# A change to a kernel

A Trainium2 kernel in Tile for eight cores. Each change is traced through the code before it is run; then its result is given, and at the end why.

## The inputs

From the reference program:

~~~python
kernel_name = 'mk_adj_resnorm_d4_adj_r2_f2ff0d'
~~~

The reference program's inputs, by name, type and shape, before any split over the cores:

~~~text
x: bfloat16 [8, 1024, 128]
adj: bfloat16 [1024, 1024]
L0_gnn_Wg0: bfloat16 [128, 128]
L0_gnn_bg0: bfloat16 [128]
L0_gnn_Wg1: bfloat16 [128, 128]
L0_gnn_bg1: bfloat16 [128]
L0_gnn_Wih: bfloat16 [4, 512, 128]
L0_gnn_Whh: bfloat16 [4, 512, 128]
L0_gnn_bih: bfloat16 [4, 512]
L0_gnn_bhh: bfloat16 [4, 512]
L1_gnn_w1_loop: bfloat16 [128, 128]
L1_gnn_w1_neigh: bfloat16 [128, 128]
L1_gnn_b1: bfloat16 [128]
L1_gnn_w2_loop: bfloat16 [128, 128]
L1_gnn_w2_neigh: bfloat16 [128, 128]
L1_gnn_b2: bfloat16 [128]
L2_gnn_W1: bfloat16 [256, 128]
L2_gnn_b1: bfloat16 [256]
L2_gnn_g1: bfloat16 [256]
L2_gnn_be1: bfloat16 [256]
L2_gnn_W2: bfloat16 [128, 256]
L2_gnn_b2: bfloat16 [128]
L2_gnn_g2: bfloat16 [128]
L2_gnn_be2: bfloat16 [128]
L3_gnn_W: bfloat16 [128, 128]
L3_gnn_a: bfloat16 [256, 1]
~~~

## The kernel

This version passes the check below.

~~~python
import numpy as np
from concourse import bass, mybir
from concourse.masks import make_identity
BF = mybir.dt.bfloat16
F32 = mybir.dt.float32
AF = mybir.ActivationFunctionType
OP = mybir.AluOpType
AX = mybir.AxisListType
ET = mybir.EngineType
RG = [list(range(8))]
EPS = 1e-5
def input_shard_spec():
    return {"x": (("core_a", "core_b", "hbm"), None, None)}
def kernel(tc, ins, outs):
    nc = tc.nc
    out = outs[0]
    V, S, G, T = nc.vector, nc.scalar, nc.gpsimd, nc.tensor
    def mm(o, l, r, start, stop):
        T.matmul(o, lhsT=l, rhs=r, start=start, stop=stop, skip_group_check=True)
    with tc.sbuf_pool(name="const", bufs=1) as cp, tc.sbuf_pool(name="work", bufs=2) as wp, tc.psum_pool(name="ps", bufs=8) as pp, tc.manual_schedule(engines={ET.PE, ET.Activation, ET.DVE}):
        def ps(shape, dtype=F32):
            return pp.tile(shape, dtype, tag="b", name="bank")
        def pair():
            return [ps([128, 4, 128]), ps([128, 4, 128])]
        ident = cp.tile([128, 128], BF, name="ident")
        make_identity(nc, ident[:])
        x_tok = cp.tile([128, 8, 128], BF, name="x_tok")
        nc.sync.dma_start(out=x_tok[:], in_=ins["x"][0].rearrange("(p k) d -> p k d", k=8))
        wg0 = cp.tile([128, 128], BF, name="wg0")
        S.dma_start(out=wg0[:], in_=ins["L0_gnn_Wg0"][:, :])
        bgr = cp.tile([1, 2, 128], BF, name="bgr")
        S.dma_start(out=bgr[:, 0, :], in_=ins["L0_gnn_bg0"][:].rearrange("(o h) -> o h", o=1))
        adj = cp.tile([128, 8, 1024], BF, name="adj")
        adj_v = ins["adj"][:, :].rearrange("(p k) s -> p k s", k=8)
        for k in range(8):
            nc.sync.dma_start(out=adj[:, k, :], in_=adj_v[:, k, :])
        S.dma_start(out=bgr[:, 1, :], in_=ins["L0_gnn_bg1"][:].rearrange("(o h) -> o h", o=1))
        wg1 = cp.tile([128, 128], BF, name="wg1")
        S.dma_start(out=wg1[:], in_=ins["L0_gnn_Wg1"][:, :])
        wih = cp.tile([128, 16, 128], BF, name="wih", tag="wih")
        nc.sync.dma_start(out=wih[:], in_=ins["L0_gnn_Wih"].rearrange("p (g h) d -> h (p g) d", h=128))
        whh = cp.tile([128, 12, 128], BF, name="whh")
        nc.sync.dma_start(out=whh[:], in_=ins["L0_gnn_Whh"][1:4].rearrange("p (g h) d -> h (p g) d", h=128))
        brow = cp.tile([128, 2048], BF, name="brow")
        G.memset(brow[:].bitcast(F32), 0.0)
        nc.sync.dma_start(out=brow[0:1, :], in_=ins["L0_gnn_bih"].rearrange("p (o g) -> o (p g)", o=1))
        nc.sync.dma_start(out=brow[1:2, :], in_=ins["L0_gnn_bhh"].rearrange("p (o g) -> o (p g)", o=1))
        w1l = cp.tile([128, 128], BF, name="w1l")
        w1n = cp.tile([128, 128], BF, name="w1n")
        w2l = cp.tile([128, 128], BF, name="w2l")
        w2n = cp.tile([128, 128], BF, name="w2n")
        w1r = cp.tile([128, 2, 128], BF, name="w1r")
        w2r = cp.tile([128, 256], BF, name="w2r")
        wx = cp.tile([128, 128], BF, name="wx")
        nc.sync.dma_start(out=w1l[:], in_=ins["L1_gnn_w1_loop"][:, :])
        nc.sync.dma_start(out=w1n[:], in_=ins["L1_gnn_w1_neigh"][:, :])
        nc.sync.dma_start(out=w2l[:], in_=ins["L1_gnn_w2_loop"][:, :])
        nc.sync.dma_start(out=w2n[:], in_=ins["L1_gnn_w2_neigh"][:, :])
        nc.sync.dma_start(out=w1r[:], in_=ins["L2_gnn_W1"].rearrange("(t h) d -> h t d", h=128))
        nc.sync.dma_start(out=w2r[:], in_=ins["L2_gnn_W2"][:, :])
        nc.sync.dma_start(out=wx[:], in_=ins["L3_gnn_W"][:, :])
        vrow = cp.tile([10, 128], BF, name="vrow")
        nc.sync.dma_start(out=vrow[0:1, :], in_=ins["L1_gnn_b1"].rearrange("(o h) -> o h", o=1))
        nc.sync.dma_start(out=vrow[1:2, :], in_=ins["L1_gnn_b2"].rearrange("(o h) -> o h", o=1))
        nc.sync.dma_start(out=vrow[2:4, :], in_=ins["L2_gnn_g1"].rearrange("(o h) -> o h", o=2))
        nc.sync.dma_start(out=vrow[4:6, :], in_=ins["L2_gnn_be1"].rearrange("(o h) -> o h", o=2))
        nc.sync.dma_start(out=vrow[6:7, :], in_=ins["L2_gnn_g2"].rearrange("(o h) -> o h", o=1))
        nc.sync.dma_start(out=vrow[7:8, :], in_=ins["L2_gnn_be2"].rearrange("(o h) -> o h", o=1))
        nc.sync.dma_start(out=vrow[8:10, :], in_=ins["L3_gnn_a"].rearrange("(o h) z -> o (h z)", o=2))
        w6 = np.zeros((8, 6, 4), np.float32)
        for i, (c, w) in enumerate([(0, 0.5), (1, 1.0), (0, 1 / 1024), (2, 0.5), (3, 1.0), (2, 1 / 1024)]):
            w6[:, i, c] = w / 8
        sel1 = cp.tile([48, 4], F32, name="sel1")
        sel1_d = nc.inline_tensor(w6.reshape(48, 4))
        nc.sync.dma_start(out=sel1[:], in_=sel1_d[:, :])
        w2 = np.tile(np.eye(2, dtype=np.float32) / 8, (8, 1))
        sel2 = cp.tile([16, 2], F32, name="sel2")
        sel2_d = nc.inline_tensor(w2)
        nc.sync.dma_start(out=sel2[:], in_=sel2_d[:, :])
        onesm = cp.tile([128, 512], BF, name="onesm")
        V.memset(onesm[:], 1.0)
        negm = cp.tile([128, 128], BF, name="negm")
        V.memset(negm[:], -1.0)
        epsc = cp.tile([128, 2], F32, name="epsc")
        V.memset(epsc[:, 0:1], EPS)
        V.memset(epsc[:, 1:2], 4 * EPS)
        cent = cp.tile([128, 128], BF, name="cent")
        V.tensor_scalar(out=cent[:], in0=ident[:], scalar1=-1.0 / 128, scalar2=None, op0=OP.add)
        ident3 = cp.tile([128, 128], BF, name="ident3")
        V.tensor_scalar(out=ident3[:], in0=ident[:], scalar1=3.0, scalar2=None, op0=OP.mult)
        cent4 = cp.tile([128, 4, 128], BF, name="cent4")
        for i in range(4):
            V.tensor_copy(out=cent4[:, i, :], in_=cent[:])
        identf = cp.tile([128, 128], F32, name="identf")
        V.tensor_copy(out=identf[:], in_=ident[:])
        def evac(dst0, src0, dst1, src1):
            V.tensor_copy(out=dst0, in_=src0)
            S.activation(out=dst1, in_=src1, func=AF.Identity)
        dinvd = cp.tile([128, 1], F32, name="dinvd")
        V.memset(dinvd[:], 1.0)
        def preload(func, t):
            S.activation(out=t[:], in_=t[:], func=func, scale=0.0)
        def warm(n):
            w_ps = ps([128, 512])
            for i in range(n):
                mm(w_ps[:], ident[:], onesm[:], True, True)
        def transpose_half(src, h):
            t_ps = ps([128, 4, 128], BF)
            for k in range(4):
                T.transpose(out=t_ps[:, k, :], in_=src[:, 4 * h + k, :], identity=ident[:])
            return t_ps
        def transpose_tok(src, name, e0=None):
            t = wp.tile([128, 8, 128], BF, name=name, tag="tT")
            p0, p1 = transpose_half(src, 0), transpose_half(src, 1)
            evac(t[:, 0:4, :], p0[:], t[:, 4:8, :], p1[:])
            return t
        xT = cp.tile([128, 8, 128], BF, name="xT")
        warm(8)
        p0, p1 = transpose_half(x_tok, 0), transpose_half(x_tok, 1)
        evac(xT[:, 0:4, :], p0[:], xT[:, 4:8, :], p1[:])
        bg4 = cp.tile([1, 2, 4, 128], BF, name="bg4")
        for i in range(2):
            V.tensor_copy(out=bg4[:, i], in_=bgr[:, i:i + 1, :].broadcast_to([1, 4, 128]))
        def dense_mm(srcT, w, brow_ap):
            z_ps = pair()
            if brow_ap is not None:
                for c in range(2):
                    mm(z_ps[c][:], onesm[0:1, 0:128], brow_ap, True, False)
            for k in range(8):
                mm(z_ps[k // 4][:, k % 4, :], srcT[:, k, :], w[:], brow_ap is None and k % 4 == 0, k % 4 == 3)
            return z_ps
        def evac_pair(z_ps, name, tag):
            z = wp.tile([128, 8, 128], BF, name=name, tag=tag)
            evac(z[:, 0:4, :], z_ps[0][:], z[:, 4:8, :], z_ps[1][:])
            return z
        adjT = cp.tile([128, 8, 1024], BF, name="adjT")
        adj_s = adj[:].rearrange("p k (q s) -> p k s q", s=8)
        def adj_tr(k):
            a_ps = ps([128, 8, 128], BF)
            for s in range(8):
                T.transpose(out=a_ps[:, s, :], in_=adj_s[:, k, s, :], identity=ident[:])
            dst = adjT[:, :, k * 128:(k + 1) * 128]
            if k % 2 == 0:
                V.tensor_copy(out=dst, in_=a_ps[:])
            else:
                S.activation(out=dst, in_=a_ps[:], func=AF.Identity)
        def adj_part(h_ps, z, c, ss, first=None, last=None):
            for s in ss:
                mm(h_ps[c][:], z[:, s, :], adjT[:, s, c * 512:(c + 1) * 512], s == first, s == last)
        def relu_evac(h_ps, dst, bias=None):
            if bias is None:
                V.tensor_scalar(out=dst[:, 0:4, :], in0=h_ps[0][:], scalar1=0.0, scalar2=None, op0=OP.max)
                S.activation(out=dst[:, 4:8, :], in_=h_ps[1][:], func=AF.Relu)
            else:
                V.tensor_scalar(out=dst[:, 0:4, :], in0=h_ps[0][:], scalar1=bias, scalar2=0.0, op0=OP.add, op1=OP.max)
                S.activation(out=dst[:, 4:8, :], in_=h_ps[1][:], func=AF.Relu, bias=bias)
        z0_ps = dense_mm(xT, wg0, bg4[:, 0])
        z0 = evac_pair(z0_ps, "z0", "z")
        for k in range(5):
            adj_tr(k)
        h1_ps = pair()
        adj_part(h1_ps, z0, 0, range(0, 4), 0)
        adj_tr(5)
        adj_part(h1_ps, z0, 0, range(4, 8), None, 7)
        adj_tr(6)
        adj_tr(7)
        adj_part(h1_ps, z0, 1, range(8), 0, 7)
        h1 = wp.tile([128, 8, 128], BF, name="h1", tag="h")
        relu_evac(h1_ps, h1)
        z1_ps = dense_mm(h1, wg1, bg4[:, 1])
        z1 = evac_pair(z1_ps, "z1", "z")
        wihT = cp.tile([128, 16, 128], BF, name="wihT")
        whhT = cp.tile([128, 12, 128], BF, name="whhT")
        def tr_blocks(dst, src, lo, hi):
            t_ps = ps([128, 8, 128], BF)
            for j in range(lo, hi):
                T.transpose(out=t_ps[:, j - lo, :], in_=src[:, j, :], identity=ident[:])
            return lambda: V.tensor_copy(out=dst[:, lo:hi, :], in_=t_ps[:, 0:hi - lo, :])
        maskT = cp.tile([128, 8, 1024], BF, name="maskT")
        def masks(ks):
            for k in ks:
                V.tensor_scalar(out=maskT[:, k, :], in0=adjT[:, k, :], scalar1=0.0, scalar2=None, op0=OP.not_equal)
        e0 = tr_blocks(wihT, wih, 0, 8)
        h2_ps = pair()
        adj_part(h2_ps, z1, 0, range(0, 4), 0)
        adj_part(h2_ps, z1, 1, range(0, 4), 0)
        e1 = tr_blocks(wihT, wih, 8, 16)
        adj_part(h2_ps, z1, 0, range(4, 8), None, 7)
        adj_part(h2_ps, z1, 1, range(4, 8), None, 7)
        e0()
        e1()
        masks(range(4))
        hT = cp.tile([128, 1024], BF, name="hT")
        hT_pk = hT[:].rearrange("h (p k) -> h k p", k=8)
        V.tensor_scalar(out=hT_pk[:, 0:4, :], in0=h2_ps[0][:], scalar1=0.0, scalar2=None, op0=OP.max)
        S.activation(out=hT_pk[:, 4:8, :], in_=h2_ps[1][:], func=AF.Relu)
        e2 = tr_blocks(whhT, whh, 0, 8)
        e3 = tr_blocks(whhT, whh, 8, 12)
        e2()
        e3()
        rsum = cp.tile([128, 8], F32, name="rsum")
        csum = cp.tile([128, 8], F32, name="csum")
        def pool_sum(src, dst):
            a = cp.tile([128, 8, 512], F32, name="sumA", tag="att")
            b = cp.tile([128, 8, 256], F32, name="sumB", tag="mn")
            G.tensor_tensor(out=a[:], in0=src[:, :, 0:512], in1=src[:, :, 512:1024], op=OP.add)
            cur, oth, n = a, b, 512
            while n > 1:
                n //= 2
                o = oth[:, :, 0:n] if n > 1 else dst[:].unsqueeze(2)
                G.tensor_tensor(out=o, in0=cur[:, :, 0:n], in1=cur[:, :, n:2 * n], op=OP.add)
                cur, oth = oth, cur
        pool_sum(adj, rsum)
        pool_sum(adjT, csum)
        dgt = wp.tile([128, 8, 128], F32, name="dgt", tag="f4", bufs=1)
        for k in range(8):
            G.tensor_tensor(out=dgt[:, k, :], in0=adjT[:, k, k * 128:(k + 1) * 128], in1=ident[:], op=OP.mult)
        GI, GF, GG, GO = 0, 1, 2, 3
        def windows(hf, p):
            if p == 3:
                return (0, 170) if hf == 0 else (510, 171)
            return hf * 512, 512 // p
        def xview(hf, p, s):
            base, N = windows(hf, p)
            start = base + s
            return hT[:, start:start + p * (N - 1) + 1:p], N
        def part_x(hf, p, s):
            xin, N = xview(hf, p, s)
            if p == 1:
                t = {g: ps([128, 512]) for g in (GI, GG, GO)}
                dst = {g: t[g][:] for g in t}
                first = (GI, GG, GO)
            else:
                t = [ps([128, 2, 256]), ps([128, 2, 256])]
                dst = {g: t[g // 2][:, g % 2, 0:N] for g in range(4) if s or g != GF}
                first = (GI, GG)
            for g in dst:
                b = (p - 1) * 4 + g
                mm(dst[g], brow[:, b * 128:(b + 1) * 128], onesm[:, 0:N], g in first, False)
            for g in dst:
                b = (p - 1) * 4 + g
                mm(dst[g], wihT[:, b, :], xin, False, s == 0)
            return t, dst
        state = {}
        def gates(hf, p, s, xt):
            t, dst = xt
            tg = "ab"[hf]
            xin, N = xview(hf, p, s)
            if s > 0:
                h_old = state[hf][1]
                for g in range(4):
                    b = (p - 2) * 4 + g
                    mm(dst[g], whhT[:, b, :], h_old, False, True)
            W = 512 if p == 1 else 256
            sfx = ("1" if p == 1 else "") + tg
            nb = 1 if p == 1 else 2
            sg = wp.tile([128, 2, W], BF, name="sg" + sfx, bufs=nb)
            so = wp.tile([128, W], BF, name="so" + sfx, bufs=nb)
            gg = wp.tile([128, W], BF, name="gg" + sfx, bufs=nb)
            if s > 0:
                S.activation(out=sg[:, :, 0:N], in_=t[0][:, :, 0:N], func=AF.Sigmoid)
            else:
                S.activation(out=sg[:, 0, 0:N], in_=dst[GI], func=AF.Sigmoid)
            S.activation(out=gg[:, 0:N], in_=dst[GG], func=AF.Tanh)
            S.activation(out=so[:, 0:N], in_=dst[GO], func=AF.Sigmoid)
            c = wp.tile([128, W], BF, name="c" + sfx, bufs=nb)
            if s == 0:
                V.tensor_tensor(out=c[:, 0:N], in0=sg[:, 0, 0:N], in1=gg[:, 0:N], op=OP.mult)
            else:
                t1 = wp.tile([128, W], BF, name="t1" + sfx, bufs=nb)
                t2 = wp.tile([128, W], BF, name="t2" + sfx, bufs=nb)
                V.tensor_tensor(out=t1[:, 0:N], in0=sg[:, 1, 0:N], in1=state[hf][0], op=OP.mult)
                V.tensor_tensor(out=t2[:, 0:N], in0=sg[:, 0, 0:N], in1=gg[:, 0:N], op=OP.mult)
                V.tensor_tensor(out=c[:, 0:N], in0=t1[:, 0:N], in1=t2[:, 0:N], op=OP.add)
            return c, so, N, W, sfx, nb
        def finish_step(hf, p, s, ctx):
            c, so, N, W, sfx, nb = ctx
            xin, N = xview(hf, p, s)
            th = wp.tile([128, W], BF, name="th" + sfx, bufs=nb)
            S.activation(out=th[:, 0:N], in_=c[:, 0:N], func=AF.Tanh)
            if s < p - 1:
                hn = wp.tile([128, W], BF, name="hn" + sfx, bufs=nb)
                V.tensor_tensor(out=hn[:, 0:N], in0=so[:, 0:N], in1=th[:, 0:N], op=OP.mult)
                state[hf] = (c[:, 0:N], hn[:, 0:N])
            else:
                V.tensor_tensor(out=xin, in0=so[:, 0:N], in1=th[:, 0:N], op=OP.mult)
        for p in (1, 2, 3, 4):
            xt = [part_x(0, p, 0), part_x(1, p, 0)]
            for s in range(p):
                ctx = []
                for hf in range(2):
                    ctx.append(gates(hf, p, s, xt[hf]))
                    if s + 1 < p:
                        xt[hf] = part_x(hf, p, s + 1)
                for hf in range(2):
                    finish_step(hf, p, s, ctx[hf])
        def ln_scale(v_ps, eps):
            st = wp.tile([128, 4, 6], F32, name="ln_st")
            mv = wp.tile([128, 4, 2], F32, name="ln_mv")
            sv = wp.tile([128, 4], F32, name="ln_sv")
            sq = wp.tile([128, 128], BF, name="ln_sq")
            for k in range(4):
                V.bn_stats(out=st[:, k, :], in_=v_ps[0][:, k, :])
                S.activation(out=sq[:], in_=v_ps[1][:, k, :], func=AF.Square, scale=128.0 ** -0.5, accum_out=sv[:, k:k + 1])
            for k in range(4):
                V.bn_aggr(out=mv[:, k, :], in_=st[:, k, :])
            rs = wp.tile([128, 8], F32, name="ln_rs")
            sd = wp.tile([128, 8], F32, name="ln_sd")
            S.activation(out=sd[:, 4:8], in_=sv[:], func=AF.Sqrt, bias=eps)
            S.activation(out=sd[:, 0:4], in_=mv[:, :, 1], func=AF.Sqrt, bias=eps)
            V.reciprocal(out=rs[:], in_=sd[:])
            return rs
        def ln_apply(dst, v_ps, rs):
            for k in range(4):
                V.tensor_scalar(out=dst[:, k, :], in0=v_ps[0][:, k, :], scalar1=rs[:, k:k + 1], scalar2=None, op0=OP.mult)
                S.activation(out=dst[:, 4 + k, :], in_=v_ps[1][:, k, :], func=AF.Copy, scale=rs[:, 4 + k:5 + k])
        SORD = (0, 4, 1, 5, 2, 6, 3, 7)
        def residual(res, idr):
            v_ps = pair()
            for c in range(2):
                mm(v_ps[c][:], idr[:], res[:, 4 * c:4 * c + 4, :], True, False)
            return v_ps
        def add_tok(v_ps, fT, rhs=None):
            for k in range(8):
                mm(v_ps[k // 4][:, k % 4, :], fT[:, k, :], cent[:] if rhs is None else rhs[:], False, k % 4 == 3)
        preload(AF.Sqrt, dinvd)
        v1 = pair()
        for k in range(8):
            mm(v1[k // 4][:, k % 4, :], xT[:, k, :], cent[:], k % 4 == 0, False)
        add_tok(v1, hT_pk)
        x1 = cp.tile([128, 8, 128], BF, name="x1")
        rs1 = ln_scale(v1, epsc[:, 0:1])
        ln_apply(x1, v1, rs1)
        vc_ps = ps([128, 10])
        mm(vc_ps[:], vrow[:], ident[0:10, 0:10], True, True)
        wt_ps = ps([128, 8, 128], BF)
        for t in range(2):
            T.transpose(out=wt_ps[:, t, :], in_=w1r[:, t, :], identity=ident[:])
            T.transpose(out=wt_ps[:, 2 + t, :], in_=w2r[:, t * 128:(t + 1) * 128], identity=ident[:])
        T.transpose(out=wt_ps[:, 4, :], in_=wx[:], identity=ident[:])
        vcol = cp.tile([128, 10], F32, name="vcol")
        V.tensor_copy(out=vcol[:], in_=vc_ps[:])
        acol = cp.tile([128, 2], BF, name="acol")
        V.tensor_copy(out=acol[:], in_=vc_ps[:, 8:10])
        wT = cp.tile([128, 5, 128], BF, name="wT")
        V.tensor_copy(out=wT[:], in_=wt_ps[:, 0:5, :])
        warm(6)
        ax_ps = pair()
        adj_part(ax_ps, x1, 0, SORD[0:4], 0)
        adj_part(ax_ps, x1, 1, SORD[0:4], 0)
        adj_part(ax_ps, x1, 0, SORD[4:8], None, 7)
        x1T = transpose_tok(x1, "x1T")
        adj_part(ax_ps, x1, 1, SORD[4:8], None, 7)
        axT = evac_pair(ax_ps, "axT", "h")
        g1_ps = pair()
        for c in range(2):
            mm(g1_ps[c][:], w1l[:], x1T[:, 4 * c:4 * c + 4, :], True, False)
        for c in range(2):
            mm(g1_ps[c][:], w1n[:], axT[:, 4 * c:4 * c + 4, :], False, True)
        g1h = wp.tile([128, 8, 128], BF, name="g1h", tag="h")
        relu_evac(g1_ps, g1h, vcol[:, 0:1])
        masks(range(4, 8))
        dcol = cp.tile([128, 8], F32, name="dcol")
        deg = cp.tile([128, 8], F32, name="deg")
        dinv = cp.tile([128, 8], F32, name="dinv")
        dhi = wp.tile([128, 8, 128], BF, name="dhi", tag="dm", bufs=1)
        dib = cp.tile([128, 8, 128], BF, name="dib")
        y2_ps = dense_mm(g1h, w2n, None)
        y2 = evac_pair(y2_ps, "y2", "z")
        g2_ps = pair()
        for c in range(2):
            mm(g2_ps[c][:], w2l[:], g1h[:, 4 * c:4 * c + 4, :], True, False)
        V.tensor_reduce(out=dcol[:], in_=dgt[:], axis=AX.X, op=OP.add)
        V.tensor_tensor(out=deg[:], in0=rsum[:], in1=csum[:], op=OP.add)
        V.scalar_tensor_tensor(out=deg[:], in0=deg[:], scalar=1.0, in1=dcol[:], op0=OP.add, op1=OP.subtract)
        S.activation(out=dinv[:], in_=deg[:], func=AF.Sqrt)
        V.reciprocal(out=dinv[:], in_=dinv[:])
        for k in range(8):
            V.tensor_scalar(out=dhi[:, k, :], in0=ident[:], scalar1=dinv[:, k:k + 1], scalar2=None, op0=OP.mult)
        adj_part(g2_ps, y2, 0, range(0, 4))
        adj_part(g2_ps, y2, 1, range(0, 4))
        adj_part(g2_ps, y2, 0, range(4, 8), None, 7)
        adj_part(g2_ps, y2, 1, range(4, 8), None, 7)
        v2 = residual(x1, ident3)
        for c in range(2):
            d_ps = ps([128, 4, 128])
            mm(d_ps[:], onesm[:, 0:128], dhi[:, 4 * c:4 * c + 4, :], True, True)
            S.activation(out=dib[:, 4 * c:4 * c + 4, :], in_=d_ps[:], func=AF.Identity)
        g2h = wp.tile([128, 8, 128], BF, name="g2h", tag="h")
        relu_evac(g2_ps, g2h, vcol[:, 1:2])
        add_tok(v2, g2h)
        rs2 = ln_scale(v2, epsc[:, 1:2])
        rsd = wp.tile([128, 8], F32, name="rsd", bufs=1)
        V.tensor_tensor(out=rsd[:], in0=rs2[:], in1=dinv[:], op=OP.mult)
        xs = wp.tile([128, 8, 128], BF, name="xs", tag="z")
        ln_apply(xs, v2, rsd)
        warm(6)
        x2 = cp.tile([128, 8, 128], BF, name="x2")
        ln_apply(x2, v2, rs2)
        ag_ps = pair()
        adj_part(ag_ps, xs, 0, SORD[0:4], 0)
        adj_part(ag_ps, xs, 1, SORD[0:4], 0)
        for c in range(2):
            adj_part(ag_ps, xs, c, SORD[4:8])
            for j in range(4):
                k = c * 4 + j
                mm(ag_ps[c][:, j, :], xs[:, k, :], ident[:], False, j == 3)
        agT = wp.tile([128, 8, 128], BF, name="agT", tag="z")
        for c in range(2):
            V.tensor_tensor(out=agT[:, 4 * c:4 * c + 4, :], in0=ag_ps[c][:], in1=dib[:, 4 * c:4 * c + 4, :], op=OP.mult)
        yb = {}
        for c in range(2):
            for t in range(2):
                yb[t, c] = ps([128, 512])
                mm(yb[t, c][:], wT[:, 2 * 0 + t, :], agT[:, 4 * c:4 * c + 4, :], True, True)
        def exchange(stat, n, sel, m, name):
            t_ps = ps([8, 128])
            T.transpose(out=t_ps[0:n, :], in_=stat[:], identity=identf[:])
            mine = wp.tile([n, 128], F32, name=name + "m", bufs=1)
            V.tensor_copy(out=mine[:], in_=t_ps[0:n, :])
            every = wp.tile([8 * n, 128], F32, name=name + "e", bufs=1)
            with tc.collective(replica_groups=RG, shared_outs=[every[:]], sems=1) as cc:
                (recv,) = cc.sems
                inc = cc.remote_dma_broadcast_einops(every[:], mine[:], remote_sem=recv, repeat="R p f -> S (R p) f")
                cc.wait_inc(recv, inc, acquire=[every[:]])
            r_ps = ps([128, m])
            mm(r_ps[:], every[:], sel[:], True, True)
            return r_ps
        def bn_scale_shift(r_ps, nt, gam, bet, name):
            m2 = wp.tile([128, nt], F32, name=name + "q")
            r = wp.tile([128, 2 * nt], F32, name=name + "r")
            V.tensor_copy(out=r[:], in_=r_ps[:])
            V.tensor_tensor(out=m2[:], in0=r[:, 0:nt], in1=r[:, 0:nt], op=OP.mult)
            var = wp.tile([128, nt], F32, name=name + "v")
            V.scalar_tensor_tensor(out=var[:], in0=r[:, nt:2 * nt], scalar=EPS, in1=m2[:], op0=OP.add, op1=OP.subtract)
            V.tensor_scalar(out=var[:], in0=var[:], scalar1=EPS, scalar2=None, op0=OP.max)
            S.activation(out=var[:], in_=var[:], func=AF.Sqrt)
            V.reciprocal(out=var[:], in_=var[:])
            sc = wp.tile([128, nt], F32, name=name + "s")
            V.tensor_tensor(out=sc[:], in0=var[:], in1=gam, op=OP.mult)
            sh = wp.tile([128, nt], F32, name=name + "h")
            V.scalar_tensor_tensor(out=sh[:], in0=r[:, 0:nt], scalar=-1.0, in1=sc[:], op0=OP.mult, op1=OP.mult)
            V.tensor_tensor(out=sh[:], in0=sh[:], in1=bet, op=OP.add)
            return sc, sh
        st1 = wp.tile([128, 6], F32, name="st1", bufs=1)
        sa1 = wp.tile([128, 2], F32, name="sa1", bufs=1)
        b6 = wp.tile([128, 3, 6], F32, name="b6", bufs=1)
        mv1 = wp.tile([128, 2, 2], F32, name="mv1", bufs=1)
        jk = wp.tile([128, 512], BF, name="jk", bufs=1)
        S.activation(out=jk[:], in_=yb[0, 0][:], func=AF.Identity, accum_out=sa1[:, 0:1])
        S.activation(out=jk[:], in_=yb[0, 0][:], func=AF.Square, accum_out=sa1[:, 1:2])
        V.bn_stats(out=b6[:, 1, :], in_=yb[1, 0][:])
        V.bn_stats(out=b6[:, 0, :], in_=yb[0, 1][:])
        V.bn_stats(out=b6[:, 2, :], in_=yb[1, 1][:])
        V.bn_aggr(out=mv1[:, 0, :], in_=b6[:, 0, :])
        V.bn_aggr(out=mv1[:, 1, :], in_=b6[:, 1:3, :])
        V.tensor_copy(out=st1[:, 2:6:3], in_=sa1[:])
        V.tensor_tensor(out=st1[:, 3:5], in0=mv1[:, :, 0], in1=mv1[:, :, 0], op=OP.mult)
        V.tensor_copy(out=st1[:, 0:2], in_=mv1[:, :, 0])
        V.tensor_tensor(out=st1[:, 3:5], in0=st1[:, 3:5], in1=mv1[:, :, 1], op=OP.add)
        r1 = exchange(st1, 6, sel1, 4, "ex1")
        wxT = wT[:, 4, :]
        wa_ps = ps([128, 2])
        mm(wa_ps[:], wxT, acol[:], True, True)
        wc_ps = ps([128, 128])
        mm(wc_ps[:], wxT, cent[:], True, True)
        wa = cp.tile([128, 2], BF, name="wa")
        waf = cp.tile([128, 2], F32, name="waf")
        wab = cp.tile([128, 3, 128], BF, name="wab")
        wc = cp.tile([128, 128], BF, name="wc")
        sc1, sh1 = bn_scale_shift(r1, 2, vcol[:, 2:4], vcol[:, 4:6], "b1")
        hb = cp.tile([128, 2, 1024], BF, name="hb", tag="wih")
        q2_ps = pair()
        for c in range(2):
            cs = slice(c * 512, (c + 1) * 512)
            S.activation(out=hb[:, 0, cs], in_=yb[0, c][:], func=AF.Relu, scale=sc1[:, 0:1], bias=sh1[:, 0:1])
            hb0 = wp.tile([128, 512], BF, name="hb0")
            V.tensor_scalar(out=hb0[:], in0=yb[1, c][:], scalar1=sc1[:, 1:2], scalar2=sh1[:, 1:2], op0=OP.mult, op1=OP.add)
            V.tensor_scalar(out=hb[:, 1, cs], in0=hb0[:], scalar1=0.0, scalar2=None, op0=OP.max)
            for t in range(2):
                mm(q2_ps[c][:], wT[:, 2 * 1 + t, :], hb[:, t, cs], t == 0, t == 1)
        st2 = wp.tile([128, 2], F32, name="st2", bufs=1)
        c6 = wp.tile([128, 2, 6], F32, name="c6", bufs=1)
        q2 = wp.tile([128, 8, 128], BF, name="q2", tag="z")
        for c in range(2):
            V.bn_stats(out=c6[:, c, :], in_=q2_ps[c][:])
            S.activation(out=q2[:, 4 * c:4 * c + 4, :], in_=q2_ps[c][:], func=AF.Identity)
        V.bn_aggr(out=st2[:], in_=c6[:])
        V.scalar_tensor_tensor(out=st2[:, 1:2], in0=st2[:, 0:1], scalar=st2[:, 0:1], in1=st2[:, 1:2], op0=OP.mult, op1=OP.add)
        r2 = exchange(st2, 2, sel2, 2, "ex2")
        V.tensor_copy(out=wa[:], in_=wa_ps[:])
        V.tensor_copy(out=waf[:], in_=wa_ps[:])
        V.tensor_copy(out=wc[:], in_=wc_ps[:])
        V.tensor_scalar(out=wab[:, 0, :], in0=onesm[:, 0:128], scalar1=waf[:, 0:1], scalar2=None, op0=OP.mult)
        V.tensor_scalar(out=wab[:, 1, :], in0=onesm[:, 0:128], scalar1=waf[:, 1:2], scalar2=None, op0=OP.mult)
        V.tensor_scalar(out=wab[:, 2, :], in0=onesm[:, 0:128], scalar1=waf[:, 0:1], scalar2=0.2, op0=OP.mult, op1=OP.mult)
        v3 = residual(x2, ident)
        sc2, sh2 = bn_scale_shift(r2, 1, vcol[:, 6:7], vcol[:, 7:8], "b2")
        csc = wp.tile([128, 128], BF, name="csc", bufs=1)
        V.tensor_scalar(out=csc[:], in0=cent[:], scalar1=sc2[:], scalar2=None, op0=OP.mult)
        shb = wp.tile([128, 128], BF, name="shb", bufs=1)
        V.tensor_scalar(out=shb[:], in0=onesm[:, 0:128], scalar1=sh2[:], scalar2=None, op0=OP.mult)
        for c in range(2):
            mm(v3[c][:], shb[:], cent4[:], False, False)
        add_tok(v3, q2, csc)
        x3 = cp.tile([128, 8, 128], BF, name="x3")
        rs3 = ln_scale(v3, epsc[:, 0:1])
        ln_apply(x3, v3, rs3)
        x3T = transpose_tok(x3, "x3T")
        preload(AF.Exp, dinvd)
        maskN = cp.tile([128, 8, 1024], BF, name="maskN", tag="mn")
        for k in range(8):
            V.tensor_scalar(out=maskN[:, k, :], in0=adj[:, k, :], scalar1=0.0, scalar2=-1e30, op0=OP.is_equal, op1=OP.mult)
        s2b_ps = pair()
        s2b = wp.tile([128, 1024], BF, name="s2b", bufs=1)
        s2b_n = s2b[:].rearrange("h (p k) -> h k p", k=8)
        for c in range(2):
            mm(s2b_ps[c][:], wab[:, 1, :], x3T[:, 4 * c:4 * c + 4, :], True, True)
            S.activation(out=s2b_n[:, 4 * c:4 * c + 4, :], in_=s2b_ps[c][:], func=AF.Identity)
        s_ps = ps([128, 8, 2])
        for k in range(8):
            mm(s_ps[:, k, :], x3T[:, k, :], wa[:], True, True)
        sc = wp.tile([128, 8, 2], F32, name="sc", bufs=1)
        V.tensor_copy(out=sc[:], in_=s_ps[:])
        sc02 = wp.tile([128, 8], F32, name="sc02", bufs=1)
        V.tensor_scalar(out=sc02[:], in0=sc[:, :, 1], scalar1=0.2, scalar2=None, op0=OP.mult)
        wh_ps = dense_mm(x3T, wc, None)
        whx = wp.tile([128, 8, 129], BF, name="whx", bufs=1)
        V.memset(whx[:, :, 128:129], 1.0)
        evac(whx[:, 0:4, 0:128], wh_ps[0][:], whx[:, 4:8, 0:128], wh_ps[1][:])
        mx = wp.tile([128, 8], F32, name="mx", bufs=1)
        for k in range(8):
            junk = wp.tile([128, 1024], BF, name="junk", tag="u")
            V.tensor_tensor_reduce(out=junk[:], in0=s2b[:], in1=maskN[:, k, :], scale=1.0, scalar=-3.0e38, op0=OP.add, op1=OP.max, accum_out=mx[:, k:k + 1])
        zz = wp.tile([128, 8], F32, name="zz", bufs=1)
        V.tensor_tensor(out=zz[:], in0=mx[:], in1=sc[:, :, 0], op=OP.add)
        mr = wp.tile([128, 8], F32, name="mr", bufs=1)
        V.scalar_tensor_tensor(out=mr[:], in0=zz[:], scalar=0.2, in1=zz[:], op0=OP.mult, op1=OP.max)
        dm = wp.tile([128, 8, 128], BF, name="dm", tag="dm", bufs=1)
        for k in range(8):
            V.tensor_scalar(out=dm[:, k, :], in0=ident[:], scalar1=mr[:, k:k + 1], scalar2=None, op0=OP.mult)
        rows = {}
        for w in (0, 2):
            for c in range(2):
                r_ps = ps([128, 512])
                mm(r_ps[:], wab[:, w, :], x3T[:, 4 * c:4 * c + 4, :], True, False)
                mm(r_ps[:], negm[:], dm[:, c * 4:(c + 1) * 4, :], False, True)
                rows[w, c] = r_ps
        att = cp.tile([128, 8, 1024], BF, name="att", tag="att")
        n_ps = [ps([128, 3, 129]) for i in range(3)]
        for j in range(8):
            u = wp.tile([128, 1024], BF, name="u")
            v = wp.tile([128, 1024], BF, name="v")
            for c in range(2):
                cs = slice(512 * c, 512 * c + 512)
                S.activation(out=u[:, cs], in_=rows[0, c][:], func=AF.Exp, bias=sc[:, j, 1:2])
                S.activation(out=v[:, cs], in_=rows[2, c][:], func=AF.Exp, bias=sc02[:, j:j + 1])
            V.tensor_tensor(out=u[:], in0=u[:], in1=v[:], op=OP.max)
            V.tensor_scalar(out=u[:], in0=u[:], scalar1=1e30, scalar2=None, op0=OP.min)
            V.tensor_tensor(out=att[:, j, :], in0=u[:], in1=maskT[:, j, :], op=OP.mult)
            for k in range(8):
                mm(n_ps[k // 3][:, k % 3, :], att[:, j, k * 128:(k + 1) * 128], whx[:, j, :], j == 0 and k % 3 == 0, j == 7 and (k % 3 == 2 or k == 7))
        preload(AF.Sqrt, dinvd)
        x4 = cp.tile([128, 8, 128], BF, name="x4")
        rden = wp.tile([128, 8], F32, name="rden", bufs=1)
        v4 = wp.tile([128, 8, 128], F32, name="v4", tag="f4", bufs=1)
        ss4 = wp.tile([128, 8], F32, name="ss4", bufs=1)
        rs4 = wp.tile([128, 8], F32, name="rs4", bufs=1)
        ev2 = cp.tile([128, 2, 8, 512], BF, name="ev", tag="mn")
        ev = [ev2[:, h] for h in range(2)]
        out_v = out.rearrange("r (p k) d -> p r (k d)", k=8)
        for i in range(3):
            V.reciprocal(out=rden[:, 3 * i:min(3 * i + 3, 8)], in_=n_ps[i][:, 0:min(3, 8 - 3 * i), 128])
        for h in range(2):
            for k in range(4 * h, 4 * h + 4):
                V.scalar_tensor_tensor(out=v4[:, k, :], in0=n_ps[k // 3][:, k % 3, 0:128], scalar=rden[:, k:k + 1], in1=x3[:, k, :], op0=OP.mult, op1=OP.add)
                sq = wp.tile([128, 128], BF, name="ln_sq")
                S.activation(out=sq[:], in_=v4[:, k, :], func=AF.Square, scale=128.0 ** -0.5, accum_out=ss4[:, k:k + 1])
            S.activation(out=rs4[:, 4 * h:4 * h + 4], in_=ss4[:, 4 * h:4 * h + 4], func=AF.Sqrt, bias=epsc[:, 0:1])
            V.reciprocal(out=rs4[:, 4 * h:4 * h + 4], in_=rs4[:, 4 * h:4 * h + 4])
            for k in range(4 * h, 4 * h + 4):
                V.tensor_scalar(out=x4[:, k, :], in0=v4[:, k, :], scalar1=rs4[:, k:k + 1], scalar2=None, op0=OP.mult)
            with tc.collective(replica_groups=RG, shared_outs=[ev[h]], sems=1) as cc:
                (recv,) = cc.sems
                inc = cc.remote_dma_broadcast_einops(ev[h], x4[:, 4 * h:4 * h + 4, :].rearrange("p k d -> p (k d)"), remote_sem=recv, repeat="R p f -> S p R f")
                cc.wait_inc(recv, inc, acquire=[ev[h]])
            for r in range(0, 8, 4):
                nc.sync.dma_start(out=out_v[:, r:r + 4, h * 512:(h + 1) * 512], in_=ev[h][:, r:r + 4, :])
~~~

## The check

Each version is built for the chip and then run in the instruction-level simulator with its race detector on. The run must end, and the outputs must be finite and agree with the reference within bounds. A version can fail by a data race, a semaphore race, a deadlock, NaN or inf, wrong values, a read of memory that it has not written, or a refusal by the build. The simulator fills memory that was never written with NaN and refuses most reads of bytes that still belong to an earlier tile. Tile gives a tile its slot at its first write; tiles of one tag take their slots in the order in which the code first writes them, while other ready work may be reordered; a deadlock over slots is found when the kernel is built.

## Change 1, to the kernel above

~~~diff
--- before.py
+++ after.py
@@ -9,6 +9,8 @@
 ET = mybir.EngineType
 RG = [list(range(8))]
 EPS = 1e-5
+FAST_LIMIT = 28.0
+IF_ENGINES = [ET.PE, ET.Activation, ET.DVE]
 def input_shard_spec():
     return {"x": (("core_a", "core_b", "hbm"), None, None)}
 def kernel(tc, ins, outs):
@@ -17,9 +19,16 @@
     V, S, G, T = nc.vector, nc.scalar, nc.gpsimd, nc.tensor
     def mm(o, l, r, start, stop):
         T.matmul(o, lhsT=l, rhs=r, start=start, stop=stop, skip_group_check=True)
-    with tc.sbuf_pool(name="const", bufs=1) as cp, tc.sbuf_pool(name="work", bufs=2) as wp, tc.psum_pool(name="ps", bufs=8) as pp, tc.manual_schedule(engines={ET.PE, ET.Activation, ET.DVE}):
+    with tc.sbuf_pool(name="const", bufs=1) as cp, tc.sbuf_pool(name="work", bufs=2) as wp, tc.manual_schedule(engines={ET.PE, ET.Activation, ET.DVE}):
+        banks = [tc.psum_pool(name="ps", bufs=8)]
+        pools = [banks[0].__enter__()]
+        def swap_pool(name, bufs):
+            if banks[0] is not None:
+                banks[0].__exit__(None, None, None)
+            banks[0] = tc.psum_pool(name=name, bufs=bufs) if bufs else None
+            pools[0] = banks[0].__enter__() if bufs else None
         def ps(shape, dtype=F32):
-            return pp.tile(shape, dtype, tag="b", name="bank")
+            return pools[0].tile(shape, dtype, tag="b", name="bank")
         def pair():
             return [ps([128, 4, 128]), ps([128, 4, 128])]
         ident = cp.tile([128, 128], BF, name="ident")
@@ -345,6 +354,33 @@
         wT = cp.tile([128, 5, 128], BF, name="wT")
         V.tensor_copy(out=wT[:], in_=wt_ps[:, 0:5, :])
         warm(6)
+        wxT = wT[:, 4, :]
+        wa_ps = ps([128, 2])
+        mm(wa_ps[:], wxT, acol[:], True, True)
+        wc_ps = ps([128, 128])
+        mm(wc_ps[:], wxT, cent[:], True, True)
+        wa = cp.tile([128, 2], BF, name="wa")
+        V.tensor_copy(out=wa[:], in_=wa_ps[:])
+        waf = cp.tile([128, 2], F32, name="waf")
+        V.tensor_copy(out=waf[:], in_=wa[:])
+        wc = cp.tile([128, 128], BF, name="wc")
+        V.tensor_copy(out=wc[:], in_=wc_ps[:])
+        wab = cp.tile([128, 3, 128], BF, name="wab")
+        V.tensor_scalar(out=wab[:, 0, :], in0=onesm[:, 0:128], scalar1=waf[:, 0:1], scalar2=None, op0=OP.mult)
+        V.tensor_scalar(out=wab[:, 1, :], in0=onesm[:, 0:128], scalar1=waf[:, 1:2], scalar2=None, op0=OP.mult)
+        V.tensor_scalar(out=wab[:, 2, :], in0=onesm[:, 0:128], scalar1=waf[:, 0:1], scalar2=0.2, op0=OP.mult, op1=OP.mult)
+        wsq = cp.tile([128, 2], F32, name="wsq")
+        V.tensor_tensor(out=wsq[:], in0=waf[:], in1=waf[:], op=OP.mult)
+        onef = cp.tile([128, 1], F32, name="onef")
+        V.memset(onef[:], 1.0)
+        n2_ps = ps([1, 2])
+        mm(n2_ps[:], onef[:], wsq[:], True, True)
+        n2 = cp.tile([1, 1], F32, name="n2")
+        V.tensor_reduce(out=n2[:], in_=n2_ps[:], axis=AX.X, op=OP.max)
+        V.tensor_scalar(out=n2[:], in0=n2[:], scalar1=FAST_LIMIT, scalar2=None, op0=OP.is_lt)
+        bad = cp.tile([1, 1], mybir.dt.int32, name="bad")
+        V.tensor_scalar(out=bad[:], in0=n2[:], scalar1=-1.0, scalar2=1.0, op0=OP.mult, op1=OP.add)
+        bad_v = nc.values_load(bad[0:1, 0:1], engines=IF_ENGINES, min_val=0, max_val=1)
         ax_ps = pair()
         adj_part(ax_ps, x1, 0, SORD[0:4], 0)
         adj_part(ax_ps, x1, 1, SORD[0:4], 0)
@@ -459,15 +495,6 @@
         V.tensor_copy(out=st1[:, 0:2], in_=mv1[:, :, 0])
         V.tensor_tensor(out=st1[:, 3:5], in0=st1[:, 3:5], in1=mv1[:, :, 1], op=OP.add)
         r1 = exchange(st1, 6, sel1, 4, "ex1")
-        wxT = wT[:, 4, :]
-        wa_ps = ps([128, 2])
-        mm(wa_ps[:], wxT, acol[:], True, True)
-        wc_ps = ps([128, 128])
-        mm(wc_ps[:], wxT, cent[:], True, True)
-        wa = cp.tile([128, 2], BF, name="wa")
-        waf = cp.tile([128, 2], F32, name="waf")
-        wab = cp.tile([128, 3, 128], BF, name="wab")
-        wc = cp.tile([128, 128], BF, name="wc")
         sc1, sh1 = bn_scale_shift(r1, 2, vcol[:, 2:4], vcol[:, 4:6], "b1")
         hb = cp.tile([128, 2, 1024], BF, name="hb", tag="wih")
         q2_ps = pair()
@@ -488,12 +515,7 @@
         V.bn_aggr(out=st2[:], in_=c6[:])
         V.scalar_tensor_tensor(out=st2[:, 1:2], in0=st2[:, 0:1], scalar=st2[:, 0:1], in1=st2[:, 1:2], op0=OP.mult, op1=OP.add)
         r2 = exchange(st2, 2, sel2, 2, "ex2")
-        V.tensor_copy(out=wa[:], in_=wa_ps[:])
-        V.tensor_copy(out=waf[:], in_=wa_ps[:])
-        V.tensor_copy(out=wc[:], in_=wc_ps[:])
-        V.tensor_scalar(out=wab[:, 0, :], in0=onesm[:, 0:128], scalar1=waf[:, 0:1], scalar2=None, op0=OP.mult)
-        V.tensor_scalar(out=wab[:, 1, :], in0=onesm[:, 0:128], scalar1=waf[:, 1:2], scalar2=None, op0=OP.mult)
-        V.tensor_scalar(out=wab[:, 2, :], in0=onesm[:, 0:128], scalar1=waf[:, 0:1], scalar2=0.2, op0=OP.mult, op1=OP.mult)
+        warm(4)
         v3 = residual(x2, ident)
         sc2, sh2 = bn_scale_shift(r2, 1, vcol[:, 6:7], vcol[:, 7:8], "b2")
         csc = wp.tile([128, 128], BF, name="csc", bufs=1)
@@ -506,60 +528,94 @@
         x3 = cp.tile([128, 8, 128], BF, name="x3")
         rs3 = ln_scale(v3, epsc[:, 0:1])
         ln_apply(x3, v3, rs3)
+        preload(AF.Exp, dinvd)
+        banks[0].__exit__(None, None, None)
+        banks[0] = None
+        n_pool = tc.psum_pool(name="num", bufs=4)
+        n_p = n_pool.__enter__()
+        n_ps = [n_p.tile([128, 2, 129], F32, tag="b", name="num") for i in range(4)]
+        swap_pool("psa", 4)
         x3T = transpose_tok(x3, "x3T")
-        preload(AF.Exp, dinvd)
-        maskN = cp.tile([128, 8, 1024], BF, name="maskN", tag="mn")
-        for k in range(8):
-            V.tensor_scalar(out=maskN[:, k, :], in0=adj[:, k, :], scalar1=0.0, scalar2=-1e30, op0=OP.is_equal, op1=OP.mult)
-        s2b_ps = pair()
-        s2b = wp.tile([128, 1024], BF, name="s2b", bufs=1)
-        s2b_n = s2b[:].rearrange("h (p k) -> h k p", k=8)
-        for c in range(2):
-            mm(s2b_ps[c][:], wab[:, 1, :], x3T[:, 4 * c:4 * c + 4, :], True, True)
-            S.activation(out=s2b_n[:, 4 * c:4 * c + 4, :], in_=s2b_ps[c][:], func=AF.Identity)
         s_ps = ps([128, 8, 2])
         for k in range(8):
             mm(s_ps[:, k, :], x3T[:, k, :], wa[:], True, True)
+        s1_ps = pair()
+        for c in range(2):
+            mm(s1_ps[c][:], wab[:, 0, :], x3T[:, 4 * c:4 * c + 4, :], True, True)
+        cj = wp.tile([128, 8], F32, name="cj", bufs=1)
+        bj = wp.tile([128, 8], F32, name="bj", bufs=1)
+        ri = wp.tile([128, 8, 128], BF, name="ri", bufs=1)
+        whx = wp.tile([128, 8, 129], BF, name="whx", bufs=1)
+        S.activation(out=cj[:], in_=s_ps[:, :, 1], func=AF.Exp, scale=0.8)
+        S.activation(out=ri[:, 0:4, :], in_=s1_ps[0][:], func=AF.Exp, scale=-0.8)
+        S.activation(out=ri[:, 4:8, :], in_=s1_ps[1][:], func=AF.Exp, scale=-0.8)
+        S.activation(out=bj[:], in_=s_ps[:, :, 1], func=AF.Exp, scale=0.2)
+        wh_ps = dense_mm(x3T, wc, None)
+        att = cp.tile([128, 8, 1024], BF, name="att", tag="att")
+        def num_mm(h, j):
+            for k in range(4 * h, 4 * h + 4):
+                mm(n_ps[k // 2][:, k % 2, :], att[:, j, k * 128:(k + 1) * 128], whx[:, j, :], j == 0 and k % 2 == 0, j == 7 and k % 2 == 1)
+        S.activation(out=whx[:, :, 128], in_=bj[:], func=AF.Copy)
+        for k in range(8):
+            S.activation(out=whx[:, k, 0:128], in_=wh_ps[k // 4][:, k % 4, :], func=AF.Copy, scale=bj[:, k:k + 1])
         sc = wp.tile([128, 8, 2], F32, name="sc", bufs=1)
         V.tensor_copy(out=sc[:], in_=s_ps[:])
-        sc02 = wp.tile([128, 8], F32, name="sc02", bufs=1)
-        V.tensor_scalar(out=sc02[:], in0=sc[:, :, 1], scalar1=0.2, scalar2=None, op0=OP.mult)
-        wh_ps = dense_mm(x3T, wc, None)
-        whx = wp.tile([128, 8, 129], BF, name="whx", bufs=1)
-        V.memset(whx[:, :, 128:129], 1.0)
-        evac(whx[:, 0:4, 0:128], wh_ps[0][:], whx[:, 4:8, 0:128], wh_ps[1][:])
-        mx = wp.tile([128, 8], F32, name="mx", bufs=1)
-        for k in range(8):
-            junk = wp.tile([128, 1024], BF, name="junk", tag="u")
-            V.tensor_tensor_reduce(out=junk[:], in0=s2b[:], in1=maskN[:, k, :], scale=1.0, scalar=-3.0e38, op0=OP.add, op1=OP.max, accum_out=mx[:, k:k + 1])
-        zz = wp.tile([128, 8], F32, name="zz", bufs=1)
-        V.tensor_tensor(out=zz[:], in0=mx[:], in1=sc[:, :, 0], op=OP.add)
-        mr = wp.tile([128, 8], F32, name="mr", bufs=1)
-        V.scalar_tensor_tensor(out=mr[:], in0=zz[:], scalar=0.2, in1=zz[:], op0=OP.mult, op1=OP.max)
-        dm = wp.tile([128, 8, 128], BF, name="dm", tag="dm", bufs=1)
-        for k in range(8):
-            V.tensor_scalar(out=dm[:, k, :], in0=ident[:], scalar1=mr[:, k:k + 1], scalar2=None, op0=OP.mult)
-        rows = {}
-        for w in (0, 2):
+        swap_pool("", 0)
+        ri_f = ri[:].rearrange("p k q -> p (k q)")
+        for h in range(2):
+            cs = slice(512 * h, 512 * h + 512)
+            for j in range(8):
+                u = wp.tile([128, 512], BF, name="uf")
+                V.tensor_scalar(out=u[:], in0=ri_f[:, cs], scalar1=cj[:, j:j + 1], scalar2=None, op0=OP.max)
+                V.tensor_tensor(out=att[:, j, cs], in0=u[:], in1=maskT[:, j, cs], op=OP.mult)
+                num_mm(h, j)
+        with tc.If(bad_v == 1):
+            swap_pool("psb", 4)
+            maskN = cp.tile([128, 8, 1024], BF, name="maskN", tag="mn")
+            for k in range(8):
+                V.tensor_scalar(out=maskN[:, k, :], in0=adj[:, k, :], scalar1=0.0, scalar2=-1e30, op0=OP.is_equal, op1=OP.mult)
+            s2b_ps = pair()
+            s2b = wp.tile([128, 1024], BF, name="s2b", bufs=1)
+            s2b_n = s2b[:].rearrange("h (p k) -> h k p", k=8)
             for c in range(2):
-                r_ps = ps([128, 512])
-                mm(r_ps[:], wab[:, w, :], x3T[:, 4 * c:4 * c + 4, :], True, False)
-                mm(r_ps[:], negm[:], dm[:, c * 4:(c + 1) * 4, :], False, True)
-                rows[w, c] = r_ps
-        att = cp.tile([128, 8, 1024], BF, name="att", tag="att")
-        n_ps = [ps([128, 3, 129]) for i in range(3)]
-        for j in range(8):
-            u = wp.tile([128, 1024], BF, name="u")
-            v = wp.tile([128, 1024], BF, name="v")
-            for c in range(2):
-                cs = slice(512 * c, 512 * c + 512)
-                S.activation(out=u[:, cs], in_=rows[0, c][:], func=AF.Exp, bias=sc[:, j, 1:2])
-                S.activation(out=v[:, cs], in_=rows[2, c][:], func=AF.Exp, bias=sc02[:, j:j + 1])
-            V.tensor_tensor(out=u[:], in0=u[:], in1=v[:], op=OP.max)
-            V.tensor_scalar(out=u[:], in0=u[:], scalar1=1e30, scalar2=None, op0=OP.min)
-            V.tensor_tensor(out=att[:, j, :], in0=u[:], in1=maskT[:, j, :], op=OP.mult)
+                mm(s2b_ps[c][:], wab[:, 1, :], x3T[:, 4 * c:4 * c + 4, :], True, True)
+                S.activation(out=s2b_n[:, 4 * c:4 * c + 4, :], in_=s2b_ps[c][:], func=AF.Identity)
+            sc02 = wp.tile([128, 8], F32, name="sc02", bufs=1)
+            V.tensor_scalar(out=sc02[:], in0=sc[:, :, 1], scalar1=0.2, scalar2=None, op0=OP.mult)
+            wh_ps = dense_mm(x3T, wc, None)
+            V.memset(whx[:, :, 128:129], 1.0)
+            evac(whx[:, 0:4, 0:128], wh_ps[0][:], whx[:, 4:8, 0:128], wh_ps[1][:])
+            mx = wp.tile([128, 8], F32, name="mx", bufs=1)
             for k in range(8):
-                mm(n_ps[k // 3][:, k % 3, :], att[:, j, k * 128:(k + 1) * 128], whx[:, j, :], j == 0 and k % 3 == 0, j == 7 and (k % 3 == 2 or k == 7))
+                junk = wp.tile([128, 1024], BF, name="junk", tag="u")
+                V.tensor_tensor_reduce(out=junk[:], in0=s2b[:], in1=maskN[:, k, :], scale=1.0, scalar=-3.0e38, op0=OP.add, op1=OP.max, accum_out=mx[:, k:k + 1])
+            zz = wp.tile([128, 8], F32, name="zz", bufs=1)
+            V.tensor_tensor(out=zz[:], in0=mx[:], in1=sc[:, :, 0], op=OP.add)
+            mr = wp.tile([128, 8], F32, name="mr", bufs=1)
+            V.scalar_tensor_tensor(out=mr[:], in0=zz[:], scalar=0.2, in1=zz[:], op0=OP.mult, op1=OP.max)
+            dm = wp.tile([128, 8, 128], BF, name="dm", tag="dm", bufs=1)
+            for k in range(8):
+                V.tensor_scalar(out=dm[:, k, :], in0=ident[:], scalar1=mr[:, k:k + 1], scalar2=None, op0=OP.mult)
+            rows = {}
+            for w in (0, 2):
+                for c in range(2):
+                    r_ps = ps([128, 512])
+                    mm(r_ps[:], wab[:, w, :], x3T[:, 4 * c:4 * c + 4, :], True, False)
+                    mm(r_ps[:], negm[:], dm[:, c * 4:(c + 1) * 4, :], False, True)
+                    rows[w, c] = r_ps
+            for j in range(8):
+                u = wp.tile([128, 1024], BF, name="u")
+                v = wp.tile([128, 1024], BF, name="v")
+                for c in range(2):
+                    cs = slice(512 * c, 512 * c + 512)
+                    S.activation(out=u[:, cs], in_=rows[0, c][:], func=AF.Exp, bias=sc[:, j, 1:2])
+                    S.activation(out=v[:, cs], in_=rows[2, c][:], func=AF.Exp, bias=sc02[:, j:j + 1])
+                V.tensor_tensor(out=u[:], in0=u[:], in1=v[:], op=OP.max)
+                V.tensor_scalar(out=u[:], in0=u[:], scalar1=1e30, scalar2=None, op0=OP.min)
+                V.tensor_tensor(out=att[:, j, :], in0=u[:], in1=maskT[:, j, :], op=OP.mult)
+                for h in range(2):
+                    num_mm(h, j)
+            swap_pool("", 0)
         preload(AF.Sqrt, dinvd)
         x4 = cp.tile([128, 8, 128], BF, name="x4")
         rden = wp.tile([128, 8], F32, name="rden", bufs=1)
@@ -569,11 +625,11 @@
         ev2 = cp.tile([128, 2, 8, 512], BF, name="ev", tag="mn")
         ev = [ev2[:, h] for h in range(2)]
         out_v = out.rearrange("r (p k) d -> p r (k d)", k=8)
-        for i in range(3):
-            V.reciprocal(out=rden[:, 3 * i:min(3 * i + 3, 8)], in_=n_ps[i][:, 0:min(3, 8 - 3 * i), 128])
         for h in range(2):
+            for i in (2 * h, 2 * h + 1):
+                V.reciprocal(out=rden[:, 2 * i:2 * i + 2], in_=n_ps[i][:, :, 128])
             for k in range(4 * h, 4 * h + 4):
-                V.scalar_tensor_tensor(out=v4[:, k, :], in0=n_ps[k // 3][:, k % 3, 0:128], scalar=rden[:, k:k + 1], in1=x3[:, k, :], op0=OP.mult, op1=OP.add)
+                V.scalar_tensor_tensor(out=v4[:, k, :], in0=n_ps[k // 2][:, k % 2, 0:128], scalar=rden[:, k:k + 1], in1=x3[:, k, :], op0=OP.mult, op1=OP.add)
                 sq = wp.tile([128, 128], BF, name="ln_sq")
                 S.activation(out=sq[:], in_=v4[:, k, :], func=AF.Square, scale=128.0 ** -0.5, accum_out=ss4[:, k:k + 1])
             S.activation(out=rs4[:, 4 * h:4 * h + 4], in_=ss4[:, 4 * h:4 * h + 4], func=AF.Sqrt, bias=epsc[:, 0:1])
@@ -586,3 +642,4 @@
                 cc.wait_inc(recv, inc, acquire=[ev[h]])
             for r in range(0, 8, 4):
                 nc.sync.dma_start(out=out_v[:, r:r + 4, h * 512:(h + 1) * 512], in_=ev[h][:, r:r + 4, :])
+        n_pool.__exit__(None, None, None)
~~~

### Trace

1. Diff, in order.
 - Hunk 1: constants `FAST_LIMIT` and `IF_ENGINES` (PE, Activation, DVE).
 - Hunk 2: the PSUM pool is entered by hand through `banks`, `pools` and `swap_pool`; `ps` takes tiles from `pools[0]`.
 - Hunk 3: `wa`, `wc`, `waf`, `wab` are computed before `ax_ps`; new `wsq`, `onef`, `n2_ps`, `n2`, `bad`, and a register `bad_v`.
 - Hunks 4 and 5: the old computations of those weights go; `warm(4)` is added before `v3`.
 - Hunk 6: pool `ps` closes, `num` (4 banks) opens, `psa` (4) opens and closes. A factored softmax fills `att` and `n_ps`. The old softmax moves into `tc.If(bad_v == 1)` with pool `psb` (4).
 - Hunk 7: `n_ps` indices go from thirds to halves; `n_pool` closes at the end.

2. Pool nesting. `ps` opens after the SBUF pools and the manual schedule. It closes after `ln_apply(x3, v3, rs3)`, its last PSUM reader in code order; `banks[0] = None`. `num` opens, then `swap_pool("psa", 4)` skips the exit because `banks[0]` is None. `swap_pool("", 0)` exits `psa` and stores None. In the If, `swap_pool("psb", 4)` opens and the closing `swap_pool("", 0)` exits before the block ends. `n_pool.__exit__` comes last, still inside the outer `with`. The order is last-in, first-out throughout. Banks: 8, then 4+4, then 4+0, then 4+4. A `num` tile is 2·129·4 = 1032 bytes, inside one 2048-byte bank.

3. Do the moved weights have their sources? `wT`, `acol` and `cent` are written above `warm(6)`. `wa` is copied from `wa_ps`, `waf` from `wa`, `wab` from `waf` and `onesm`. Rounding `waf` through bf16 leaves `wab` slots 0 and 1 the same, since those were rounded to bf16 anyway. Slot 2 moves by a rounding. Every later reader finds its name.

4. The test value. `mm(n2_ps[:], onef[:], wsq[:], True, True)` contracts 128 partitions, both operands fp32, output [1, 2]. The exchange's matmul of `every` and `sel` is also fp32. `tensor_reduce` on DVE takes one PSUM input and gives [1,1]; `is_lt` gives 1 or 0; `bad` = 1 − that, an exact 0 or 1 cast to int32. The register load reads bytes DVE wrote into `bad`, and Tile tracks that dependence. The value lies within `min_val=0, max_val=1`.

5. PSUM slots in the old pool near here: `v1` two, `vc_ps`, `wt_ps`, `w_ps`, `wa_ps`, `wc_ps`, `n2_ps` make eight. `ax_ps` then needs freed slots. `v1` is freed by `ln_apply(x1, v1, rs1)`, earlier in code, and `vc_ps`, `wt_ps` by copies ahead of the new matmuls. PE waits for `wsq` before `n2_ps`; `wsq` needs only `wa_ps`, an earlier matmul. No cycle. Later, removing `wa_ps` and `wc_ps` from the region with `yb` frees two banks there.

6. Slots in `psa`, 4 slots, 7 tiles: `p0`, `p1`, `s_ps`, `s1_ps[0]` take the four. `s1_ps[1]` needs one; `p0` and `p1` are freed by the `evac` into `x3T`, which `s_ps` already needs. `wh_ps[0]` takes the other. `wh_ps[1]` waits either for `s1_ps[0]`, freed by the first `ri` exponential, or for `s_ps`. Could `s_ps` be held until after `wh_ps` is consumed? Its last reader is `V.tensor_copy(out=sc[:], in_=s_ps[:])`. That sits later in the text, but on DVE nothing ahead of it needs `wh_ps`. The Activation reads of `s_ps` (`cj`, `bj`) both precede the `whx` writes. The wait is satisfied whichever slot is chosen.

7. Slots in `psb`: `s2b_ps` two, `wh_ps` two, then four `rows` tiles. The first two are freed by Identity evacuations, the next two by `evac`. The first `rows` matmul can wait on those; the second one needs `dm`, made from `mx` and `zz`, which need `s2b` and not `rows`. No cycle.

8. Accumulation bits. `n_ps[k // 2][:, k % 2, :]` with start at `j == 0 and k % 2 == 0`. For h=0: k=0 starts bank 0, k=1 starts nothing, k=2 starts bank 1. For h=1, k=4 and 6 start banks 2 and 3. By the Trainium skill's PSUM page, a starting matmul clears the bits of the whole bank, so the odd k overwrites its own columns at j=0 and adds from j=1 to 7. At j=0 no partial sum of the other half exists yet. If the block runs, j=0 starts again with the same flags and replaces the sums. All eight k are written before `rden` reads column 128.

9. The algebra. The old weight is exp(leaky(s1+s2)) = max(exp(s1+s2), exp(0.2(s1+s2))). Dividing by exp(s1+0.2·s2) gives max(exp(0.8·s2), exp(−0.8·s1)). `cj` is the first, per source token; `ri` is the second, per target column from `wab[:, 0, :]`; `bj` = exp(0.2·s2) multiplies both `whx` columns 0–127 and column 128. The factor exp(s1) belongs to the target and cancels in `rden`. Index order: `ri_f` flattens (k q) as `rows` did, and `cs` of width 512 matches `maskT[:, j, cs]`; `num_mm(h, j)` reads columns k·128 for k in 4h..4h+3, exactly the half just written. The values agree.

10. Range. LayerNorm bounds a row norm by about sqrt(128) = 11.3; with n2 < 28, |s| stays below about 60. Exponents reach 48 and 12, so about 7e20 and 1.6e5, and the reverse near 1e-26; bf16 and fp32 hold both. If n2 is larger, the fast part still runs and could overflow, and an inf there could itself fail the check; `att`, `whx` and `n_ps` are all rewritten in the block from `rows`, `sc` and `wh_ps`, and none of those reads `ri` or `cj`. Whether the drawn weights exceed the limit is not printed.

11. The If. Its instructions are only PE, Activation and DVE work, the engines that hold `bad_v`; no DMA or Pool instruction is inside. `maskN`, tag `mn`, is written only there; `ev2` follows in the same slot and is written by the collective, so it reads nothing of `maskN`. If the block is skipped, who writes the tiles read after it? `n_ps` by the fast loop, `x3` before. Nothing made only in the block is read after it. The weights are not sharded and are the same on each core, so the cores branch alike before the collective. Tile schedules the block as one unit and supplies its semaphores.

12. Overwrites inside the block: `whx` and `att` are the same tiles the fast matmuls read, so tracked write-after-read waits apply. `dm` reuses the slot of `dhi`, last read before `dib`.

13. Space. New SBUF: `ri` 2048, `uf` two slots of 1024, a few 32-byte tiles; under 5 KiB. `const` sums to about 128.8 KB and `work` to about 72 KB, near 201,000 bytes against about 208 KiB usable. The margin exceeds 5 KiB.

14. `preload(AF.Exp, dinvd)` leaves 1 in `dinvd`. The later Identity and Copy calls are, by the Trainium skill's ScalarE page, filler in every set. `scale=bj[:, k:k + 1]` is a [128,1] fp32 pointer, a legal form.

15. No fault was found. The riskiest new access is the reuse of PSUM banks across pools and inside the conditional. It is closed by the last readers preceding each exit in code and by `swap_pool("", 0)` inside the block. The residual doubt lies in the builder's treatment of the block and in overflow if the drawn weights exceed the limit. The forecast is a pass.

Verdict before the run: it passes the check (chance of passing: 77 in 100).

### Result

The version passed the check.

## Why change 1 passed

A near version deadlocked:

~~~text
concourse.bass_interp.DeadlockException: Deadlock detected!
Core 0, ins I-1477, BassTilePoolBoundary (release boundary of pool psa) from kernel.py::27 deadlocked waiting for instruction I-1613, InstTensorCopy from kernel.py::106 to complete in instruction I-1477
Core 0, ins I-1477, BassTilePoolBoundary (release boundary of pool psa) from kernel.py::27 deadlocked waiting for instruction I-1614, InstActivation from kernel.py::107 to complete in instruction I-1477
Core 0, ins I-1590, BassTileConditionalBlock from kernel.py::572 deadlocked waiting for instruction I-1477, BassTilePoolBoundary (release boundary of pool psa) from kernel.py::27 to complete in instruction I-1590
[cut]
~~~

From that version to this one:

~~~diff
--- before.py
+++ after.py
@@ -583,4 +583,5 @@
             sc02 = wp.tile([128, 8], F32, name="sc02", bufs=1)
             V.tensor_scalar(out=sc02[:], in0=sc[:, :, 1], scalar1=0.2, scalar2=None, op0=OP.mult)
+            wh_ps = dense_mm(x3T, wc, None)
             V.memset(whx[:, :, 128:129], 1.0)
             evac(whx[:, 0:4, 0:128], wh_ps[0][:], whx[:, 4:8, 0:128], wh_ps[1][:])
~~~

The place most easily broken is the hand-closed pool `psa`. `swap_pool("", 0)` releases it just before `with tc.If(bad_v == 1):`, yet the arm uses the name `wh_ps` again in `evac(whx[:, 0:4, 0:128], wh_ps[0][:], ...)`. The line that keeps it right is the arm's own `wh_ps = dense_mm(x3T, wc, None)`. It rebinds the name to two tiles of `psb`, opened and closed inside the arm, so the last readers of the `psa` tiles are the `whx` activations and the `sc` copy, all ahead of the release.

The near version differs by that one line. There the arm's `evac` read the `psa` tiles. Its message shows the circle: the release boundary of `psa` (I-1477) waits for I-1613, an InstTensorCopy, and I-1614, an InstActivation, which match the two instructions of `evac`. The conditional block I-1590 waits for I-1477. The copies are evidently inside that block, so none can start.

The language description agrees that an `If` is scheduled as one unit, and that a release depends on all accessors.

On a chip. No chip run of this version is shown, and a pass in the simulator leaves that open.

The trace in hindsight. The forecast was right. Step 15 names the deciding condition, last readers ahead of each pool exit, but asserts it. Step 7 counts `wh_ps` among the `psb` tiles without noting that this rebinding keeps `psa` readers out of the arm, and step 11 tests only reads after the block. No step that bears on the outcome is false; step 1 lists the close of `n_pool` under hunk 7, though the diff prints it as an eighth hunk. Recounted: seven `psa` tiles on four slots, eight tiles before `ax_ps`, 1032 bytes per `num` tile, about 128.8 KB plus 73.5 KB with tiles padded to 32 bytes, near 202,300 of about 212,800 bytes. Step 13's 72 KB and 201,000 bytes are a little low, but the margin it claims still holds. The pass settles step 15's doubts about the builder's handling of the block and overflow with the drawn weights. Step 10 rested on values not printed; which way `bad_v` went is not shown.

To carry over. When code moves into an `If` after a hand-closed tile pool, and the arm opens a pool on the same banks or bytes, check that every tile name read in the arm is bound to a pool still open there, since a read of the released pool's tile then makes the release and the block wait for each other.
